# A change to a kernel

A Trainium2 kernel in raw Bass. Each change is traced through the code before it is run; then its result is given, and at the end why.

## The inputs

From the reference program:

~~~python
kernel_name = 'mk_dlrm_tower_d1_rec_r8_8e6c21'
~~~

The reference program's inputs, by name, type and shape:

~~~text
r_dense_features: float32 [2048, 128]
ids: int32 [2048, 26]
tbl_0: float32 [12500, 128]
tbl_1: float32 [1250, 128]
tbl_2: float32 [12500, 128]
tbl_3: float32 [125000, 128]
tbl_4: float32 [12500, 128]
tbl_5: float32 [12500, 128]
tbl_6: float32 [1000, 128]
tbl_7: float32 [1250, 128]
tbl_8: float32 [1250, 128]
tbl_9: float32 [1000, 128]
tbl_10: float32 [1250, 128]
tbl_11: float32 [12500, 128]
tbl_12: float32 [1250, 128]
tbl_13: float32 [12500, 128]
tbl_14: float32 [12500, 128]
tbl_15: float32 [1000, 128]
tbl_16: float32 [1000, 128]
tbl_17: float32 [1000, 128]
tbl_18: float32 [1000, 128]
tbl_19: float32 [12500, 128]
tbl_20: float32 [1000, 128]
tbl_21: float32 [1250, 128]
tbl_22: float32 [1000, 128]
tbl_23: float32 [1250, 128]
tbl_24: float32 [1250, 128]
tbl_25: float32 [1000, 128]
W_top1: float32 [607, 512]
b_top1: float32 [512]
W_top2: float32 [512, 256]
b_top2: float32 [256]
W_top3: float32 [256, 1]
~~~

## The kernel

This version passes the check below. Parts that the changes do not touch are left out, as marked.

~~~python
from collections import namedtuple
from contextlib import ExitStack
import concourse.bass as bass
from concourse import mybir
F32 = mybir.dt.float32
F32R = mybir.dt.float32r
I32 = mybir.dt.int32
ALU = mybir.AluOpType
ACT = mybir.ActivationFunctionType
P = 128
LOOKED_UP = (6, 9, 15, 16, 17, 18, 20, 22, 25)
GATHERED = tuple(f for f in range(26) if f not in LOOKED_UP)
FEATURES = 1 + len(GATHERED) + len(LOOKED_UP)
ROWS = 1 + len(GATHERED)
LOOKUPS = len(LOOKED_UP)
PAIRS = FEATURES * (FEATURES - 1) // 2
# ... lines 17 to 23 stand in the diff
TALL = GROUP * FEATURES
QUAD = 32
ACROSS = (GROUP - 1) * QUAD + QUAD - 4
TURN = BANK // P
TURNS = -(-ROWS // TURN)
UNIT = 8
UNITS = GROUPS // UNIT
COLS_TURNS = -(-LATER // TURN)
K_PAIRS = 3
PK = PAIRS // K_PAIRS
K1 = 1 + K_PAIRS
K_ROWS = 8
HOTS = LOOKUPS * K_ROWS
H1_SLOTS = 2
HOT_SLOTS = 4
ID_SLOTS = 2
ID_BANKS = 1
FIRST_TILES = (0, 1, TILES)
RING_ROWS = 44
# ... lines 43 to 93 stand in the diff
    first_pair, dense_again = D, D + PAIRS
    COLS_STEPS = (-(-COLS_TURNS // 2), COLS_TURNS // 2)
    with ExitStack() as ctx:
        def sb(name, shape, dt=F32):
            return ctx.enter_context(nc.sbuf_tensor(name, shape, dt))
        def sem(name):
            return ctx.enter_context(nc.semaphore(name))
        ident = sb("ident", [P, P])
# ... lines 102 to 105 left out
        w3_sb = sb("w3_sb", [P, N2])
        b1_sb = sb("b1_sb", [P, N1])
        b2_sb = sb("b2_sb", [P, N2])
# ... lines 109 to 112 left out
        index = sb("index", [P, tiles, 26], I32)
        rows = sb("rows", [P, RING_ROWS, D])
        turned = sb("turned", [P, 2, GROUPS, TALL])
        table_ids = sb("table_ids", [P, ID_SLOTS, CHUNK], I32)
        one_hot = sb("one_hot", [RK, HOT_SLOTS, CHUNK], F32R)
# ... lines 118 to 140 stand in the diff
        row_number = ctx.enter_context(nc.psum_tensor("row_number", [P, BANK], F32))
        late_bank = [ctx.enter_context(nc.psum_tensor(f"late_bank{i}", [P, BANK], F32)) for i in range(2)]
        ident_made = sem("ident_made")
        numbers_made = sem("numbers_made")
# ... lines 145 to 157 left out
        id_rows_loaded = sem("id_rows_loaded")
# ... lines 159 to 166 left out
        found_copied = sem("found_copied")
        first_placed = sem("first_placed")
        found_placed = sem("found_placed")
# ... lines 170 to 172 left out
        gram_copied = [sem(f"gram_copied{i}") for i in range(2)]
        cols_turned = sem("cols_turned")
        cols_copied = [sem(f"cols_copied{i}") for i in range(2)]
        pairs_turned = sem("pairs_turned")
        pairs_hi_made = sem("pairs_hi_made")
        pairs_split = sem("pairs_split")
        dense_hi_made = sem("dense_hi_made")
        dense_split = sem("dense_split")
        h1_summed = sem("h1_summed")
        h1_made = sem("h1_made")
        h1_hi_made = sem("h1_hi_made")
        h1_split = sem("h1_split")
        h1_used = sem("h1_used")
        h2_summed = sem("h2_summed")
        h2_made = sem("h2_made")
        y_summed = sem("y_summed")
        y_copied = sem("y_copied")
        y_turned = sem("y_turned")
        y_rows_copied = sem("y_rows_copied")
        stored = sem("stored")
        w1_rows = w1[first_pair:first_pair + PAIRS, :].rearrange("(k p) n -> p k n", p=PK)
        weight_loads = [
# ... lines 195 to 199 left out
            (b1_sb[:], b1),
            (b2_sb[:], b2),
        ]
        index_tiles = ids.rearrange("(n p) f -> p n f", p=P)
# ... lines 204 to 232 stand in the diff
            for g in turns:
                n = t * TURNS + g
                engine.wait_ge(dense_split, TILES + chunk.first + t - 1)
                engine.wait_ge(rows_turned, chunk.first * TURNS + n + 1)
                f0, f1 = turn_range(g)
                to = turned[:, t % 2].rearrange("p i (q f) -> p f q i", q=GROUP)
# ... lines 239 to 245 stand in the diff
            to = turned[:, t % 2].rearrange("p i (q f) -> p f q i", q=GROUP)[:, ROWS:FEATURES]
            of = looked_up[:, :, t * P:(t + 1) * P].rearrange("p s (q i) -> p s q i", q=GROUP)
            copy(to, of).then_inc(placed, 1)
        def wait_all_rows(engine, turns):
            for i in range(2):
# ... lines 251 to 259 stand in the diff
            elif chunk.n == 0:
                bank = late_bank[s % 2]
            else:
                bank = (spare_bank, *late_bank)[s % 3]
# ... lines 264 to 266 left out
        def height(k):
            return P if k == 0 else PK
        block = ctx.enter_context(nc.Block())
        @block.sync
        def _(sp):
            def load_dense(n):
                if n >= tiles:
                    return
                if n * ROWS >= RING_ROWS:
                    sp.wait_ge(rows_turned, turns_until(n * ROWS - RING_ROWS))
                sp.dma_start(rows[:, n * ROWS % RING_ROWS, :], dense_tiles[n]).then_inc(dense_loaded[n % RING_TILES], DMA)
            def load_ids(chunk, s):
                lookup = chunk.n * LOOKUPS + s
                sp.wait_ge(one_hot_made, max(lookup - ID_SLOTS + 1, LOOKUPS) * K_ROWS)
                sp.dma_start(table_ids[:, lookup % ID_SLOTS, 0:width(chunk)],
                             ids_t[LOOKED_UP[s], chunk.first * P:(chunk.first + chunk.tiles) * P].partition_broadcast(P)
                             ).then_inc(ids_loaded[s], DMA)
            def load_table(s):
                of = tables[LOOKED_UP[s]].rearrange("(p k) d -> p (k d)", k=K_ROWS)
                sp.dma_start(raw[s][0:SPREAD], of[0:SPREAD]).then_inc(table_loaded[s], DMA)
# ... lines 287 to 302 stand in the diff
            for s in range(1, LOOKUPS):
                load_table(s)
                if s == 4:
                    load_dense(1)
# ... lines 307 to 310 left out
            for chunk in CHUNKS[:-1]:
                following, ahead = CHUNKS[chunk.n + 1], chunk.first + RING_TILES
                load_ids(following, 0)
# ... lines 314 to 338 stand in the diff
            pool.iota(row_number_int[:], pattern=[[1, K_ROWS]], base=0, channel_multiplier=K_ROWS).then_inc(numbers_made, 1)
            pool.wait_ge(ident_made, 1)
            pool.affine_select(out=ident[:], in_=ident[:], compare_op=ALU.not_equal, fill=1.0, base=0,
# ... lines 342 to 354 left out
        def _(pe):
            def look_up(chunk, blocks):
                for n in blocks:
                    s, k = divmod(n, K_ROWS)
                    if k == 0 and s >= LATE:
                        wait_all_rows(pe, chunk.first * TURNS)
                    if k == 0 and found_before(chunk, s) >= 0:
                        pe.wait_ge(found_copied, (chunk.n + 1) * LOOKUPS + found_before(chunk, s) + 1)
                    if k == 0 and s == 1:
                        pe.wait_ge(y_copied, max(chunk.n, 1))
                    pe.wait_ge(one_hot_made, chunk.n * HOTS + n + 1)
                    hot = one_hot[:, n % HOT_SLOTS, 0:width(chunk)]
                    bank = found_bank(chunk, s)
                    pe.matmul(bank, table_hi[:, s, k, :], hot, start=k == 0, stop=False)
                    pe.matmul(bank, table_lo[:, s, k, :], hot, start=False, stop=k == K_ROWS - 1).then_inc(one_hot_used, 1)
# ... lines 370 to 384 left out
            def products(chunk, t, u):
# ... lines 386 to 392 left out
                pe.wait_ge(gram_copied[n % 2], UNITS + (chunk.first * UNITS + n) // 2)
                for k in range(UNIT):
                    for q in range(GROUP):
                        sample = turned[:, t % 2, u * UNIT + k, q * FEATURES:(q + 1) * FEATURES]
# ... lines 397 to 514 stand in the diff
                    pe.wait_ge(id_values_made, 1)
                if s >= ID_BANKS:
                    pe.wait_ge(ids_copied, s - ID_BANKS + 1)
# ... lines 518 to 528 left out
            pe.wait_ge(ids_copied, LOOKUPS)
            turn_rows(CHUNKS[0], 0, range(TURNS))
            pe.wait_ge(weights_loaded, len(weight_loads) * DMA)
            pe.wait_ge(w1_lo_made, K1)
# ... lines 533 to 539 stand in the diff
                for n in blocks:
                    s = n // K_ROWS
                    if n == K_ROWS - 1 and chunk.n > 0:
                        act.wait_ge(first_placed, chunk.n)
                        act.wait_ge(found_placed, chunk.first - chunk.n)
                    if n % K_ROWS == K_ROWS - 1:
# ... lines 546 to 618 stand in the diff
            act.sem_inc(y_copied, 1)
            def round_table(s):
                act.wait_ge(table_loaded[s], DMA)
                act.wait_ge(table_rest_loaded[s], DMA)
# ... lines 623 to 648 left out
            act.wait_ge(lo_made, LOOKUPS)
            copy_rows(act, CHUNKS[0], 0, (0, 2, 4))
            act.wait_ge(w2_lo_made, 1)
# ... lines 652 to 658 stand in the diff
                wide = width(chunk)
                for n in blocks:
                    s, k = divmod(n, K_ROWS)
# ... lines 662 to 670 left out
                    else:
                        last = nc.vector.tensor_tensor(hot, table_ids[0:RK, (chunk.n * LOOKUPS + s) % ID_SLOTS, 0:wide],
                                                       row_number[0:RK, k:k + 1].broadcast_to([RK, wide]), ALU.is_equal)
                    last.then_inc(one_hot_made, 1)
            def copy(to, of):
                return nc.vector.tensor_tensor(to, of, of, ALU.max)
            def split_dense(chunk, t):
                samples = slice(t * P, (t + 1) * P)
                dense_t = turned[:, t % 2].rearrange("p i (q f) -> p f q i", q=GROUP)[:, 0]
                hi, lo = (part[:, 0, samples].rearrange("p (q i) -> p q i", q=GROUP) for part in (input_hi, input_lo))
# ... lines 681 to 723 stand in the diff
            dve.wait_ge(id_rows_loaded, DMA)
            nc.vector.tensor_copy(id_values, id_rows).then_inc(id_values_made, 1)
            dve.wait_ge(numbers_made, 1)
            nc.vector.tensor_copy(row_number[0:RK, 0:K_ROWS], row_number_int[:]).then_inc(numbers_ready, 1)
# ... lines 728 to 744 left out
            for k in range(K1):
                dve.wait_ge(w1_hi_made, k + 1)
                nc.vector.tensor_tensor(w1_lo[0:height(k), k], w1_raw[0:height(k), k],
                                        w1_hi[0:height(k), k].bitcast(F32), ALU.subtract).then_inc(w1_lo_made, 1)
            dve.wait_ge(w1_lo_made, K1)
            dve.wait_ge(lo_made, LOOKUPS)
            place_found(dve, CHUNKS[0], 0)
# ... lines 752 to 758 stand in the diff
def _rows_by_slot(d):
    at = {}
    for a in range(FEATURES):
# ... lines 762 to 788 left out
~~~

## The check

Each version is built for the chip and then run in the instruction-level simulator with its race detector on. The run must end, and the outputs must be finite and agree with the reference within bounds. A version can fail by a data race, a semaphore race, a deadlock, NaN or inf, wrong values, a read of memory that it has not written, or a refusal by the build. The simulator fills memory that was never written with NaN and refuses most reads of bytes that still belong to an earlier tile. The race detector takes semaphore waits and drains, with what follows from them, as order. Queue order serves between TensorE's matmuls and transposes, except in the row-tile case below; on another engine it does not order a compute instruction's write after an earlier compute instruction's read, whatever the distance. It also counts as data races, when nothing orders them, two engines on one PSUM bank and 32-partition quadrant, reads included; two matmuls from different row tiles of one tiling mode into one bank and quadrant; and two Pool instructions in which different Q7 cores both read or both write the same 16 partitions, the cores being counted from each operand's start partition. A wait on an engine's compute instruction covers its earlier compute instructions. Most reads of SBUF or PSUM bytes last written under another tensor's name are refused, padding included.

## Change 1, to the kernel above

~~~diff
--- before.py
+++ after.py
@@ -17,7 +17,8 @@
 LATER = FEATURES - 1
 BANK = 512
 TILES = 4
-SIZES = (4, 4, 4, 4)
+CHUNK_COUNT = 4
+HALF = TILES // 2
 CHUNK = TILES * P
 GROUP = 4
 GROUPS = P // GROUP
@@ -43,51 +44,47 @@
 RING_TILES = 3
 LATE = 6
 LATE_BLOCKS = {("columns", 6): 4, ("pairs", 2): 4, **{("layer1", n): 4 for n in range(4)}}
-BLOCKS = {
-    2: {("unit", 0, 1): 6, ("unit", 0, 2): 6, ("unit", 0, 3): 6, ("unit", 1, 0): 7, ("unit", 1, 1): 7,
-        ("unit", 1, 2): 8, ("unit", 1, 3): 8, **LATE_BLOCKS},
-    4: {("unit", 0, 1): 2, ("unit", 0, 2): 3, ("unit", 0, 3): 3, **{("unit", 1, u): 4 for u in range(UNITS)},
-        **{("unit", t, u): 3 for t in (2, 3) for u in range(UNITS)}, **LATE_BLOCKS},
-}
-assert all(sum(blocks.values()) == HOTS and sum(n for step, n in blocks.items() if step[0] == "unit") == LATE * K_ROWS
-           for blocks in BLOCKS.values())
+BLOCKS = {("unit", 0, 1): 2, ("unit", 0, 2): 3, ("unit", 0, 3): 3, **{("unit", 1, u): 4 for u in range(UNITS)},
+          **{("unit", t, u): 3 for t in (2, 3) for u in range(UNITS)}, **LATE_BLOCKS}
+assert sum(BLOCKS.values()) == HOTS and sum(n for step, n in BLOCKS.items() if step[0] == "unit") == LATE * K_ROWS
+STEPS = ([("unit", t, u) for t in range(TILES) for u in range(UNITS)] + [("columns", g) for g in range(COLS_TURNS)]
+         + [("pairs", k) for k in range(K_PAIRS)] + [("layer1", n) for n in range(4)])
 LAYER2_AFTER = ((), (0,), (), (1, 2))
 DMA = 16
 SPREAD = 112
-Chunk = namedtuple("Chunk", "n first tiles")
-CHUNKS = [Chunk(n, sum(SIZES[:n]), tiles) for n, tiles in enumerate(SIZES)]
-def width(chunk):
-    return chunk.tiles * P
-def groups_in(chunk):
-    return chunk.tiles * GROUPS
-def steps_of(tiles):
-    return ([("unit", t, u) for t in range(tiles) for u in range(UNITS)] + [("columns", g) for g in range(COLS_TURNS)]
-            + [("pairs", k) for k in range(K_PAIRS)] + [("layer1", n) for n in range(4)])
+Part = namedtuple("Part", "n first tiles at")
+CHUNKS = [Part(n, n * TILES, TILES, 0) for n in range(CHUNK_COUNT)]
+LAST = CHUNKS[-1]
+EARLY = Part(LAST.n, LAST.first, HALF, 0)
+FINAL = Part(LAST.n + 1, LAST.first + HALF, HALF, HALF)
+PARTS = len(CHUNKS) + 1
+def width(part):
+    return part.tiles * P
+def groups_in(part):
+    return part.tiles * GROUPS
+def samples_of(part):
+    return slice(part.at * P, (part.at + part.tiles) * P)
 def offset(row):
     return row * FEATURES - row * (row + 1) // 2
 def turn_range(g):
     return g * TURN, min((g + 1) * TURN, ROWS)
-def turns_before(u, awaited):
-    if awaited and u >= UNITS - 1:
-        return range(TURNS - 1, TURNS - 1 + (u == UNITS))
+def turns_before(u):
     return range(-(-u * TURNS // UNITS), min(-(-(u + 1) * TURNS // UNITS), TURNS))
 def turns_until(row):
     return row // ROWS * TURNS + row % ROWS // TURN + 1
-def blocks_before(chunk, step):
-    steps = steps_of(chunk.tiles)
-    return sum(BLOCKS[chunk.tiles].get(before, 0) for before in steps[:steps.index(step)])
-def blocks_after(chunk, *step):
-    first = blocks_before(chunk, step)
-    return range(first, first + BLOCKS[chunk.tiles].get(step, 0))
-def hots_after(chunk, *step):
-    blocks = blocks_after(chunk, *step)
+def blocks_before(step):
+    return sum(BLOCKS.get(before, 0) for before in STEPS[:STEPS.index(step)])
+def blocks_after(*step):
+    return range(blocks_before(step), blocks_before(step) + BLOCKS.get(step, 0))
+def hots_after(*step):
+    blocks = blocks_after(*step)
     first = 0 if step == ("unit", 0, 0) else min(blocks.start + HOT_SLOTS, HOTS)
     return range(first, min(blocks.stop + HOT_SLOTS, HOTS))
 def dlrm_tower(nc, dense, ids, ids_t, tables, w1, b1, w2, b2, w3, out):
     B, D = dense.shape
     H1, H2 = w1.shape[1], w2.shape[1]
     N1, N2 = H1 // P, H2 // P
-    tiles = sum(SIZES)
+    tiles = CHUNK_COUNT * TILES
     RK = tables[LOOKED_UP[0]].shape[0] // K_ROWS
     assert D == P and PK * K_PAIRS == PAIRS and B == tiles * P
     assert all(tables[f].shape[0] == RK * K_ROWS for f in LOOKED_UP) and K_ROWS % HOT_SLOTS == 0
@@ -118,23 +115,26 @@
         looked_up = sb("looked_up", [P, LOOKUPS, CHUNK])
         input_hi = sb("input_hi", [P, K1, CHUNK], F32R)
         input_lo = sb("input_lo", [P, K1, CHUNK], F32R)
-        y = sb("y", [P, CHUNKS[-1].first])
+        y = sb("y", [P, LAST.first])
         gram = sb("gram", [P, TILES * GROUPS, LATER])
         h1_hi = sb("h1_hi", [P, H1_SLOTS, CHUNK], F32R)
         h1_lo = sb("h1_lo", [P, H1_SLOTS, CHUNK], F32R)
-        pairs = turned[:, (TILES - 1) % 2].rearrange("p i f -> p (i f)")[:, 0:GROUP * PAIRS].rearrange("p (q f) -> p q f", q=GROUP)
+        pairs_room = turned[:, (TILES - 1) % 2].rearrange("p i f -> p (i f)")[:, 0:GROUP * PAIRS]
         raw = [room[0:RK, n * K_ROWS * D:(n + 1) * K_ROWS * D]
                for room in (looked_up[:, 0:LOOKUPS - 2].rearrange("p s b -> p (s b)"), turned[:].rearrange("p a i f -> p (a i f)"))
                for n in range(room.shape[1] // (K_ROWS * D))][0:LOOKUPS]
         late_room = gram[:].rearrange("p a f -> p (a f)")
         h2 = late_room[:, 0:N2 * CHUNK].rearrange("p (n b) -> p n b", n=N2)
-        last_y = late_room[0:1, N2 * CHUNK:(N2 + 1) * CHUNK]
+        half_room = HALF * GROUPS * LATER
+        early_pairs_room = late_room[:, half_room:half_room + GROUP * PAIRS]
+        half_h2 = late_room[:, half_room:half_room + N2 * HALF * P].rearrange("p (n b) -> p n b", n=N2)
+        last_y = late_room[0:1, half_room + N2 * HALF * P:half_room + N2 * HALF * P + CHUNK]
         w1_raw = late_room[:, 0:K1 * H1].rearrange("p (k n) -> p k n", k=K1)
         w2_raw = late_room[:, K1 * H1:K1 * H1 + N1 * H2]
         w1_again = looked_up[:, LOOKUPS - 3, :]
-        y_rows = table_ids[0:CHUNKS[-1].first, 0, 0:P].bitcast(F32)
-        id_rows = table_ids[0:26, 0, 0:SIZES[0] * P]
-        id_values = table_ids[0:26, 1, 0:SIZES[0] * P].bitcast(F32)
+        y_rows = table_ids[0:LAST.first, 0, 0:P].bitcast(F32)
+        id_rows = table_ids[0:26, 0, 0:CHUNK]
+        id_values = table_ids[0:26, 1, 0:CHUNK].bitcast(F32)
         turn_bank = [ctx.enter_context(nc.psum_tensor(f"turn_bank{i}", [P, TURN, P], F32)) for i in range(2)]
         gram_bank = [ctx.enter_context(nc.psum_tensor(f"gram_bank{i}", [P, BANK], F32)) for i in range(2)]
         spare_bank = ctx.enter_context(nc.psum_tensor("spare_bank", [P, BANK], F32))
@@ -204,29 +204,43 @@
         dense_tiles = dense.rearrange("(n p) d -> n p d", p=P)
         free_bank = [bank[:] for bank in (*gram_bank, spare_bank)]
         whole_turn_bank = [turn_bank[i][:].rearrange("p f b -> p (f b)") for i in range(2)]
-        cols_bank = [*whole_turn_bank, *free_bank, whole_turn_bank[0], free_bank[0]]
-        pairs_bank = free_bank
+        whole_cols_bank = [*whole_turn_bank, *free_bank, whole_turn_bank[0], free_bank[0]]
+        half_cols_bank = [spare_bank[:], row_number[:], late_bank[1][:], *free_bank[0:2], spare_bank[:], row_number[:]]
+        whole_pairs_bank = free_bank
+        half_pairs_bank = [bank[:, 0:HALF * P] for bank in (gram_bank[1], spare_bank, row_number)]
         h1_bank = [late_bank[n % 2][:] for n in range(N1)]
-        h2_bank = [free_bank[2], free_bank[0]]
+        whole_h2_bank = [free_bank[2], free_bank[0]]
+        half_h2_bank = [spare_bank[:], row_number[:]]
         y_bank = late_bank[0][:, 0:TILES]
-        y_rows_bank = late_bank[1][0:CHUNKS[-1].first, 0:P]
+        y_rows_bank = late_bank[1][0:LAST.first, 0:P]
         last_y_bank = late_bank[0][0:1, :]
-        assert len(cols_bank) == COLS_TURNS and len(h2_bank) == N2 and len(LAYER2_AFTER) == N1
+        assert len(whole_cols_bank) == len(half_cols_bank) == COLS_TURNS and len(half_h2_bank) == N2 and len(LAYER2_AFTER) == N1
+        def pairs_of(part):
+            room = early_pairs_room if part is EARLY else pairs_room
+            return room[0:groups_in(part)].rearrange("p (q f) -> p q f", q=GROUP)
+        def cols_bank(part, g):
+            return (whole_cols_bank if part.tiles == TILES else half_cols_bank)[g][0:groups_in(part)]
+        def pairs_bank(part, k):
+            return (whole_pairs_bank if part.tiles == TILES else half_pairs_bank)[k][0:PK]
+        def h2_bank(part, n):
+            return (whole_h2_bank if part.tiles == TILES else half_h2_bank)[n][:, 0:width(part)]
+        def h2_of(part, n):
+            return h2[:, n] if part.tiles == TILES else half_h2[:, n]
         def copy_products(engine, chunk, n):
             mine = int(engine is nc.scalar)
             copy = nc.scalar.copy if mine else nc.vector.tensor_copy
             engine.wait_ge(gram_done, chunk.first * UNITS + n + 1)
             of = gram_bank[mine][0:ACROSS, 0:UNIT * LATER].rearrange("p (k f) -> p k f", k=UNIT)
-            copy(gram[0:ACROSS, n * UNIT:(n + 1) * UNIT, :], of).then_inc(gram_copied[mine], 1)
-        def copy_cols(engine, chunk, g):
+            room = n % (HALF * UNITS) if chunk is LAST else n
+            copy(gram[0:ACROSS, room * UNIT:(room + 1) * UNIT, :], of).then_inc(gram_copied[mine], 1)
+        def copy_cols(engine, part, g):
             copy = nc.scalar.copy if g % 2 else nc.vector.tensor_copy
-            high = groups_in(chunk)
             if g < 2:
-                engine.wait_ge(dense_split, TILES + chunk.first + chunk.tiles)
-            engine.wait_ge(cols_turned, chunk.n * COLS_TURNS + g + 1)
+                engine.wait_ge(dense_split, TILES + part.first + part.tiles)
+            engine.wait_ge(cols_turned, part.n * COLS_TURNS + g + 1)
             for i in range(g * TURN, min((g + 1) * TURN, LATER)):
-                of = cols_bank[g][0:high, i % TURN * P:(i % TURN + 1) * P].rearrange("p (q f) -> p q f", q=GROUP)
-                last = copy(pairs[0:high, :, offset(i):offset(i + 1)], of[:, :, i + 1:FEATURES])
+                of = cols_bank(part, g)[:, i % TURN * P:(i % TURN + 1) * P].rearrange("p (q f) -> p q f", q=GROUP)
+                last = copy(pairs_of(part)[:, :, offset(i):offset(i + 1)], of[:, :, i + 1:FEATURES])
             last.then_inc(cols_copied[g % 2], 1)
         def copy_rows(engine, chunk, t, turns):
             copy = nc.scalar.copy if engine is nc.scalar else nc.vector.tensor_copy
@@ -239,7 +253,8 @@
                 of = turn_bank[n % 2][:, 0:f1 - f0, :].rearrange("p f (q i) -> p f q i", q=GROUP)
                 copy(to[:, f0:f1], of).then_inc(rows_copied[n % 2], 1)
         def place_found(engine, chunk, t):
-            copy, placed = (nc.scalar.copy, found_placed) if engine is nc.scalar else (nc.vector.tensor_copy, first_placed)
+            copy = nc.scalar.copy if engine is nc.scalar else nc.vector.tensor_copy
+            placed = first_placed if t == 0 else found_placed
             engine.wait_ge(found_copied, (chunk.n + 2) * LOOKUPS)
             if t >= 2:
                 engine.wait_ge(gram_done, (chunk.first + t - 1) * UNITS)
@@ -251,9 +266,9 @@
                 if (turns + 1 - i) // 2 > 0:
                     engine.wait_ge(rows_copied[i], (turns + 1 - i) // 2)
         def id_bank(s):
-            return spare_bank[0:RK, 0:width(CHUNKS[0])]
+            return spare_bank[0:RK, 0:CHUNK]
         def id_slot(s):
-            return looked_up[0:RK, LOOKUPS - 2 + (s + 1) % 2, 0:width(CHUNKS[0])]
+            return looked_up[0:RK, LOOKUPS - 2 + (s + 1) % 2, 0:CHUNK]
         def found_bank(chunk, s):
             if s >= LATE:
                 bank = whole_turn_bank[(s + 1) % 2]
@@ -287,16 +302,16 @@
                 sp.dma_start(raw[s][SPREAD:RK], of[SPREAD:RK]).then_inc(table_rest_loaded[s], DMA)
             def store_rows():
                 sp.wait_ge(y_rows_copied, 1)
-                sp.dma_start(out[0:CHUNKS[-1].first * P, :].rearrange("(n p) o -> n (p o)", p=P), y_rows).then_inc(stored, DMA)
-            def store_last(chunk):
-                sp.wait_ge(y_copied, chunk.n + 2)
-                sp.dma_start(out[chunk.first * P:(chunk.first + chunk.tiles) * P, :].rearrange("b n -> n b"),
-                             last_y[:, 0:width(chunk)]).then_inc(stored, DMA)
+                sp.dma_start(out[0:LAST.first * P, :].rearrange("(n p) o -> n (p o)", p=P), y_rows).then_inc(stored, DMA)
+            def store_half(part):
+                sp.wait_ge(y_copied, part.n + 2)
+                sp.dma_start(out[part.first * P:(part.first + part.tiles) * P, :].rearrange("b n -> n b"),
+                             last_y[:, samples_of(part)]).then_inc(stored, DMA)
             def load_index(i):
                 first, end = [*FIRST_TILES, tiles][i:i + 2]
                 sp.dma_start(index[:, first:end, :], index_tiles[:, first:end, :]).then_inc(index_loaded[i], DMA)
             load_index(0)
-            sp.dma_start(id_rows, ids_t[:, 0:width(CHUNKS[0])]).then_inc(id_rows_loaded, DMA)
+            sp.dma_start(id_rows, ids_t[:, 0:CHUNK]).then_inc(id_rows_loaded, DMA)
             load_table(0)
             load_dense(0)
             load_index(1)
@@ -314,25 +329,20 @@
                 load_ids(following, 1)
                 load_dense(ahead)
                 load_ids(following, 2)
-                if chunk.tiles == 2:
-                    load_ids(following, 3)
-                    load_dense(ahead + 1)
-                    load_ids(following, 4)
-                    load_ids(following, 5)
-                else:
-                    load_dense(ahead + 1)
-                    load_ids(following, 3)
-                    load_ids(following, 4)
-                    load_dense(ahead + 2)
-                    load_ids(following, 5)
-                    load_dense(ahead + 3)
+                load_dense(ahead + 1)
+                load_ids(following, 3)
+                load_ids(following, 4)
+                load_dense(ahead + 2)
+                load_ids(following, 5)
+                load_dense(ahead + 3)
                 for s in range(LATE, LOOKUPS):
                     load_ids(following, s)
-            for n in range(CHUNKS[-1].first + RING_TILES, tiles):
+            for n in range(LAST.first + RING_TILES, tiles):
                 load_dense(n)
             store_rows()
-            store_last(CHUNKS[-1])
-            sp.wait_ge(stored, 2 * DMA)
+            store_half(EARLY)
+            store_half(FINAL)
+            sp.wait_ge(stored, 3 * DMA)
         @block.gpsimd
         def _(pool):
             pool.memset(ident[:], 0.0).then_inc(ident_made, 1)
@@ -397,118 +407,155 @@
                         last = pe.matmul(gram_bank[n % 2][q * QUAD:q * QUAD + FEATURES, k * LATER:(k + 1) * LATER],
                                          sample, sample[:, 0:LATER], start=True, stop=True)
                 last.then_inc(gram_done, 1)
-            def turn_products(chunk, g, more):
-                high = groups_in(chunk)
+            def turn_products(part, g):
                 if g == 0:
                     for i in range(2):
-                        pe.wait_ge(gram_copied[i], UNITS + (chunk.first + chunk.tiles) * UNITS // 2)
-                if more and cols_bank[g] is free_bank[2]:
-                    pe.wait_ge(found_copied, (chunk.n + 2) * LOOKUPS + LATE - 2)
-                if g >= COLS_TURNS - 2:
-                    pe.wait_ge(cols_copied[0], chunk.n * COLS_STEPS[0] + g - (COLS_TURNS - 2) + 1)
+                        pe.wait_ge(gram_copied[i], UNITS + (part.first + part.tiles) * UNITS // 2)
+                if part.tiles == TILES:
+                    if g == 2 and part is not LAST:
+                        pe.wait_ge(found_copied, (part.n + 2) * LOOKUPS + LATE - 2)
+                    if g >= COLS_TURNS - 2:
+                        pe.wait_ge(cols_copied[0], part.n * COLS_STEPS[0] + g - (COLS_TURNS - 2) + 1)
+                else:
+                    if g == 0:
+                        pe.wait_ge(y_rows_copied, 1)
+                    if g >= COLS_TURNS - 2:
+                        pe.wait_ge(cols_copied[g - (COLS_TURNS - 2)], part.n * COLS_STEPS[g - (COLS_TURNS - 2)] + 1)
                 for i in range(g * TURN, min((g + 1) * TURN, LATER)):
-                    last = pe.transpose(cols_bank[g][0:high, i % TURN * P:i % TURN * P + ACROSS], gram[0:ACROSS, 0:high, i],
-                                        ident[0:ACROSS, 0:ACROSS])
+                    last = pe.transpose(cols_bank(part, g)[:, i % TURN * P:i % TURN * P + ACROSS],
+                                        gram[0:ACROSS, 0:groups_in(part), i], ident[0:ACROSS, 0:ACROSS])
                 last.then_inc(cols_turned, 1)
-            def turn_pairs(chunk, k):
-                high = groups_in(chunk)
+            def turn_pairs(part, k):
+                high = groups_in(part)
                 if k == 0:
                     for i in range(2):
-                        pe.wait_ge(cols_copied[i], (chunk.n + 1) * COLS_STEPS[i])
-                to = pairs_bank[k][0:PK, 0:width(chunk)].rearrange("p (t q i) -> p q t i", q=GROUP, i=GROUPS)
+                        pe.wait_ge(cols_copied[i], (part.n + 1) * COLS_STEPS[i])
+                to = pairs_bank(part, k).rearrange("p (t q i) -> p q t i", q=GROUP, i=GROUPS)
                 for q in range(GROUP):
-                    last = pe.transpose(to[:, q], pairs[0:high, q, k * PK:(k + 1) * PK], ident[0:high, 0:high])
+                    last = pe.transpose(to[:, q], pairs_of(part)[:, q, k * PK:(k + 1) * PK], ident[0:high, 0:high])
                 last.then_inc(pairs_turned, 1)
-            def add_layer1(chunk, n, k):
-                p, cols, wide = height(k), slice(n * P, (n + 1) * P), width(chunk)
+            def add_layer1(part, n, k):
+                p, cols = height(k), slice(n * P, (n + 1) * P)
                 for w, x in ((w1_hi, input_hi), (w1_hi, input_lo), (w1_lo, input_hi)):
-                    last = pe.matmul(h1_bank[n][:, 0:wide], w[0:p, k, cols], x[0:p, k, 0:wide],
+                    last = pe.matmul(h1_bank[n][:, 0:width(part)], w[0:p, k, cols], x[0:p, k, samples_of(part)],
                                      start=k == 0 and x is input_hi and w is w1_hi, stop=k == K1 - 1 and w is w1_lo)
                 return last
-            def dense_ahead(chunk, n, more):
+            def dense_ahead(part, n):
                 if n == 0:
-                    pe.wait_ge(dense_split, TILES + chunk.first + chunk.tiles)
-                    pe.wait_ge(y_copied, chunk.n + 1)
-                if more:
-                    pe.wait_ge(found_copied, (chunk.n + 2) * LOOKUPS + LATE - 1 + n)
-                add_layer1(chunk, n, 0)
-            def layer1(chunk, n):
+                    pe.wait_ge(dense_split, TILES + part.first + part.tiles)
+                    pe.wait_ge(y_copied, part.n + 1)
+                if part.tiles == TILES:
+                    pe.wait_ge(found_copied, (part.n + 2) * LOOKUPS + LATE - 1 + n)
+                elif n == 1:
+                    pe.wait_ge(cols_copied[0], part.n * COLS_STEPS[0] + 2)
+                add_layer1(part, n, 0)
+            def layer1(part, n):
                 if n >= 2:
-                    pe.wait_ge(h1_split, chunk.n * N1 + n - 1)
+                    pe.wait_ge(h1_split, part.n * N1 + n - 1)
                 for k in range(int(n < 2), K1):
                     if n == 0:
-                        pe.wait_ge(pairs_split, chunk.n * K_PAIRS + k)
-                    last = add_layer1(chunk, n, k)
+                        pe.wait_ge(pairs_split, part.n * K_PAIRS + k)
+                    last = add_layer1(part, n, k)
                 last.then_inc(h1_summed, 1)
-            def layer2(chunk, k):
-                wide = width(chunk)
-                pe.wait_ge(h1_split, chunk.n * N1 + k + 1)
+            def layer2(part, k):
+                wide = width(part)
+                pe.wait_ge(h1_split, part.n * N1 + k + 1)
                 for n in range(N2):
                     for w, x in ((w2_hi, h1_hi), (w2_hi, h1_lo), (w2_lo, h1_hi)):
-                        last = pe.matmul(h2_bank[n][:, 0:wide], w[:, k, n * P:(n + 1) * P], x[:, k % H1_SLOTS, 0:wide],
+                        last = pe.matmul(h2_bank(part, n), w[:, k, n * P:(n + 1) * P], x[:, k % H1_SLOTS, 0:wide],
                                          start=k == 0 and x is h1_hi and w is w2_hi, stop=k == N1 - 1 and w is w2_lo)
                     if k == N1 - 1:
                         last.then_inc(h2_summed, 1)
                     elif n == N2 - 1:
                         last.then_inc(h1_used, 1)
-            def layer3(chunk):
-                pe.wait_ge(h2_made, (chunk.n + 2) * N2)
-                for t in range(chunk.tiles):
+            def layer3(part):
+                pe.wait_ge(h2_made, (part.n + 2) * N2)
+                for t in range(part.tiles):
                     for k in range(N2):
-                        last = pe.matmul(y_bank[:, t:t + 1], h2[:, k, t * P:(t + 1) * P], w3_sb[:, k:k + 1],
+                        last = pe.matmul(y_bank[:, t:t + 1], h2_of(part, k)[:, t * P:(t + 1) * P], w3_sb[:, k:k + 1],
                                          start=k == 0, stop=k == N2 - 1)
                 last.then_inc(y_summed, 1)
-            def last_layer3(chunk):
-                wide = width(chunk)
+            def half_layer3(part):
                 for k in range(N2):
-                    pe.wait_ge(h2_made, (chunk.n + 1) * N2 + k + 1)
-                    last = pe.matmul(last_y_bank[:, 0:wide], w3_sb[:, k:k + 1], h2[:, k, 0:wide], start=k == 0, stop=k == N2 - 1)
+                    pe.wait_ge(h2_made, (part.n + 1) * N2 + k + 1)
+                    last = pe.matmul(last_y_bank[:, 0:width(part)], w3_sb[:, k:k + 1], h2_of(part, k), start=k == 0, stop=k == N2 - 1)
                 last.then_inc(y_summed, 1)
-            def turn_outputs(chunk):
-                pe.wait_ge(y_copied, chunk.n + 1)
+            def turn_outputs():
+                pe.wait_ge(y_copied, LAST.n + 1)
                 pe.transpose(y_rows_bank, y[:], ident[:]).then_inc(y_turned, 1)
             def work_off(chunk, following):
-                more = following is not None
-                for t in range(chunk.tiles):
-                    awaited = not more and t == chunk.tiles - 2
+                for t in range(TILES):
                     for u in range(UNITS):
-                        if t + 1 < chunk.tiles:
-                            turn_rows(chunk, t + 1, turns_before(u, awaited))
+                        if t + 1 < TILES:
+                            turn_rows(chunk, t + 1, turns_before(u))
                         products(chunk, t, u)
-                        if more:
-                            look_up(following, blocks_after(chunk, "unit", t, u))
-                        elif t == 0 and u == UNITS - 1:
-                            turn_outputs(chunk)
-                    if awaited:
-                        turn_rows(chunk, t + 1, turns_before(UNITS, awaited))
-                dense_ahead(chunk, 0, more)
+                        look_up(following, blocks_after("unit", t, u))
+                dense_ahead(chunk, 0)
                 for g in range(COLS_TURNS):
-                    turn_products(chunk, g, more)
-                    if more:
-                        if g == COLS_TURNS - 1:
-                            pe.wait_ge(cols_copied[1], chunk.n * COLS_STEPS[1] + 1)
-                        look_up(following, blocks_after(chunk, "columns", g))
+                    turn_products(chunk, g)
+                    if g == COLS_TURNS - 1:
+                        pe.wait_ge(cols_copied[1], chunk.n * COLS_STEPS[1] + 1)
+                    look_up(following, blocks_after("columns", g))
                 for k in range(K_PAIRS):
                     turn_pairs(chunk, k)
-                    if more:
-                        look_up(following, blocks_after(chunk, "pairs", k))
-                if not more:
-                    pe.wait_ge(y_rows_copied, 1)
-                dense_ahead(chunk, 1, more)
+                    look_up(following, blocks_after("pairs", k))
+                dense_ahead(chunk, 1)
                 for n in range(N1):
                     layer1(chunk, n)
-                    if more:
-                        look_up(following, blocks_after(chunk, "layer1", n))
+                    look_up(following, blocks_after("layer1", n))
                     for k in LAYER2_AFTER[n]:
                         layer2(chunk, k)
-                if more:
-                    turn_rows(following, 0, range(0, 2))
+                turn_rows(following, 0, range(0, 2))
                 layer2(chunk, N1 - 1)
-                if more:
-                    turn_rows(following, 0, range(2, TURNS))
-                    layer3(chunk)
-                else:
-                    last_layer3(chunk)
+                turn_rows(following, 0, range(2, TURNS))
+                layer3(chunk)
+            def work_off_last():
+                for t in range(HALF):
+                    for u in range(UNITS):
+                        turn_rows(LAST, t + 1, turns_before(u))
+                        products(LAST, t, u)
+                    if t == 0:
+                        turn_outputs()
+                turn_rows(LAST, 3, (0,))
+                dense_ahead(EARLY, 0)
+                for g in range(COLS_TURNS):
+                    turn_products(EARLY, g)
+                pe.wait_ge(cols_copied[1], EARLY.n * COLS_STEPS[1] + 2)
+                products(LAST, 2, 0)
+                for k in range(K_PAIRS):
+                    turn_pairs(EARLY, k)
+                turn_rows(LAST, 3, (1,))
+                pe.wait_ge(pairs_split, EARLY.n * K_PAIRS + 1)
+                products(LAST, 2, 1)
+                dense_ahead(EARLY, 1)
+                layer1(EARLY, 0)
+                turn_rows(LAST, 3, (2,))
+                layer1(EARLY, 1)
+                products(LAST, 2, 2)
+                layer2(EARLY, 0)
+                layer1(EARLY, 2)
+                turn_rows(LAST, 3, (3,))
+                products(LAST, 2, 3)
+                layer2(EARLY, 1)
+                layer1(EARLY, 3)
+                layer2(EARLY, 2)
+                layer2(EARLY, 3)
+                turn_rows(LAST, 3, (4,))
+                half_layer3(EARLY)
+                for u in range(UNITS):
+                    products(LAST, 3, u)
+                dense_ahead(FINAL, 0)
+                for g in range(COLS_TURNS):
+                    turn_products(FINAL, g)
+                for k in range(K_PAIRS):
+                    turn_pairs(FINAL, k)
+                dense_ahead(FINAL, 1)
+                for n in range(N1):
+                    layer1(FINAL, n)
+                    for k in LAYER2_AFTER[n]:
+                        layer2(FINAL, k)
+                layer2(FINAL, N1 - 1)
+                half_layer3(FINAL)
             def spread_ids(s):
                 if s == 0:
                     pe.wait_ge(ident_made, 2)
@@ -533,7 +580,7 @@
             pe.wait_ge(w2_lo_made, 1)
             for chunk in CHUNKS[:-1]:
                 work_off(chunk, CHUNKS[chunk.n + 1])
-            work_off(CHUNKS[-1], None)
+            work_off_last()
         @block.scalar
         def _(act):
             def copy_found(chunk, blocks):
@@ -546,73 +593,95 @@
                         act.wait_ge(one_hot_used, (chunk.n + 1) * HOTS + n + 1)
                         bank = found_bank(chunk, s)
                         nc.scalar.copy(looked_up[:, s, 0:width(chunk)], bank).then_inc(found_copied, 1)
-            def copy_pairs(chunk, k):
-                wide = width(chunk)
-                act.wait_ge(pairs_turned, chunk.n * K_PAIRS + k + 1)
-                nc.scalar.copy(input_hi[0:PK, 1 + k, 0:wide], pairs_bank[k][0:PK, 0:wide]).then_inc(pairs_hi_made, 1)
-            def relu1(chunk, n):
-                wide = width(chunk)
+            def copy_pairs(part, k):
+                act.wait_ge(pairs_turned, part.n * K_PAIRS + k + 1)
+                nc.scalar.copy(input_hi[0:PK, 1 + k, samples_of(part)], pairs_bank(part, k)).then_inc(pairs_hi_made, 1)
+            def relu1(part, n):
+                wide = width(part)
                 if n >= H1_SLOTS:
-                    act.wait_ge(h1_used, chunk.n * (N1 - 1) + n - H1_SLOTS + 1)
-                act.wait_ge(h1_summed, chunk.n * N1 + n + 1)
+                    act.wait_ge(h1_used, part.n * (N1 - 1) + n - H1_SLOTS + 1)
+                act.wait_ge(h1_summed, part.n * N1 + n + 1)
                 for to, made in ((h1_hi[:, n % H1_SLOTS, 0:wide], h1_hi_made), (h1_bank[n][:, 0:wide], h1_made)):
                     nc.scalar.activation(to, h1_bank[n][:, 0:wide], ACT.Relu, bias=b1_sb[:, n:n + 1]).then_inc(made, 1)
-            def relu2(chunk, n):
-                wide = width(chunk)
-                act.wait_ge(h2_summed, chunk.n * N2 + n + 1)
-                nc.scalar.activation(h2[:, n, 0:wide], h2_bank[n][:, 0:wide], ACT.Relu,
-                                     bias=b2_sb[:, n:n + 1]).then_inc(h2_made, 1)
+            def relu2(part, n):
+                act.wait_ge(h2_summed, part.n * N2 + n + 1)
+                nc.scalar.activation(h2_of(part, n), h2_bank(part, n), ACT.Relu, bias=b2_sb[:, n:n + 1]).then_inc(h2_made, 1)
             def copy_output_rows():
                 act.wait_ge(one_hot_made, len(CHUNKS) * HOTS)
                 act.wait_ge(y_turned, 1)
                 nc.scalar.copy(y_rows, y_rows_bank).then_inc(y_rows_copied, 1)
-            def copy_output(chunk, last):
-                act.wait_ge(y_summed, chunk.n + 1)
-                if last:
-                    nc.scalar.copy(last_y[:, 0:width(chunk)], last_y_bank[:, 0:width(chunk)]).then_inc(y_copied, 1)
+            def copy_output(part):
+                act.wait_ge(y_summed, part.n + 1)
+                if part.tiles < TILES:
+                    nc.scalar.copy(last_y[:, samples_of(part)], last_y_bank[:, 0:width(part)]).then_inc(y_copied, 1)
                 else:
-                    nc.scalar.copy(y[:, chunk.first:chunk.first + chunk.tiles], y_bank[:, 0:chunk.tiles]).then_inc(y_copied, 1)
+                    nc.scalar.copy(y[:, part.first:part.first + part.tiles], y_bank[:, 0:part.tiles]).then_inc(y_copied, 1)
             def work_off(chunk, following):
-                more = following is not None
-                for t in range(chunk.tiles):
-                    awaited = not more and t == chunk.tiles - 2
+                for t in range(TILES):
                     for u in range(UNITS):
-                        if u == 0 and t == chunk.tiles - 2:
-                            place_found(act, chunk, chunk.tiles - 1)
-                            if more:
-                                copy_found(following, range(blocks_before(chunk, ("unit", t, 0))))
-                        if t + 1 < chunk.tiles:
-                            copy_rows(act, chunk, t + 1, turns_before(u, awaited))
+                        if u == 0 and t == TILES - 2:
+                            place_found(act, chunk, TILES - 1)
+                            copy_found(following, range(blocks_before(("unit", t, 0))))
+                        if t + 1 < TILES:
+                            copy_rows(act, chunk, t + 1, turns_before(u))
                         if u % 2:
                             copy_products(act, chunk, t * UNITS + u)
-                        if u == 1 and t < chunk.tiles - 2:
+                        if u == 1 and t < TILES - 2:
                             place_found(act, chunk, t + 1)
-                        if more and t >= chunk.tiles - 2:
-                            copy_found(following, blocks_after(chunk, "unit", t, u))
-                        if not more and t == 0 and u == UNITS - 1:
-                            copy_output_rows()
-                    if awaited:
-                        copy_rows(act, chunk, t + 1, turns_before(UNITS, awaited))
+                        if t >= TILES - 2:
+                            copy_found(following, blocks_after("unit", t, u))
                 for g in range(COLS_TURNS):
                     if g % 2:
                         copy_cols(act, chunk, g)
-                    if more:
-                        copy_found(following, blocks_after(chunk, "columns", g))
+                    copy_found(following, blocks_after("columns", g))
                 for k in range(K_PAIRS):
                     copy_pairs(chunk, k)
-                    if more:
-                        copy_found(following, blocks_after(chunk, "pairs", k))
+                    copy_found(following, blocks_after("pairs", k))
                 for n in range(N1):
                     relu1(chunk, n)
-                    if more:
-                        copy_found(following, blocks_after(chunk, "layer1", n))
-                if more:
-                    copy_rows(act, following, 0, (0,))
+                    copy_found(following, blocks_after("layer1", n))
+                copy_rows(act, following, 0, (0,))
                 for n in range(N2):
                     relu2(chunk, n)
-                if more:
-                    copy_rows(act, following, 0, (2, 4))
-                copy_output(chunk, not more)
+                copy_rows(act, following, 0, (2, 4))
+                copy_output(chunk)
+            def work_off_last():
+                for t in range(HALF):
+                    for u in range(UNITS):
+                        copy_rows(act, LAST, t + 1, [g for g in turns_before(u) if g % 2 == 0])
+                        if u % 2:
+                            copy_products(act, LAST, t * UNITS + u)
+                        if u == 1 and t == 0:
+                            place_found(act, LAST, 1)
+                    if t == 0:
+                        copy_output_rows()
+                copy_rows(act, LAST, 3, (0,))
+                for g in range(1, COLS_TURNS, 2):
+                    copy_cols(act, EARLY, g)
+                for k in range(K_PAIRS):
+                    copy_pairs(EARLY, k)
+                copy_products(act, LAST, 2 * UNITS + 1)
+                relu1(EARLY, 0)
+                copy_rows(act, LAST, 3, (2,))
+                relu1(EARLY, 1)
+                relu1(EARLY, 2)
+                copy_products(act, LAST, 2 * UNITS + 3)
+                relu1(EARLY, 3)
+                for n in range(N2):
+                    relu2(EARLY, n)
+                copy_rows(act, LAST, 3, (4,))
+                copy_output(EARLY)
+                for u in range(1, UNITS, 2):
+                    copy_products(act, LAST, 3 * UNITS + u)
+                for g in range(1, COLS_TURNS, 2):
+                    copy_cols(act, FINAL, g)
+                for k in range(K_PAIRS):
+                    copy_pairs(FINAL, k)
+                for n in range(N1):
+                    relu1(FINAL, n)
+                for n in range(N2):
+                    relu2(FINAL, n)
+                copy_output(FINAL)
             act.sem_inc(found_copied, LOOKUPS)
             act.sem_inc(gram_copied[1], UNITS)
             act.sem_inc(h2_made, N2)
@@ -652,7 +721,7 @@
             act.wait_ge(w1_lo_made, K1)
             for chunk in CHUNKS[:-1]:
                 work_off(chunk, CHUNKS[chunk.n + 1])
-            work_off(CHUNKS[-1], None)
+            work_off_last()
         @block.vector
         def _(dve):
             def one_hots(chunk, blocks):
@@ -681,43 +750,69 @@
                 copy(hi, dense_t).then_inc(dense_hi_made, 1)
                 dve.wait_ge(dense_hi_made, chunk.first + t + 1)
                 nc.vector.tensor_tensor(lo, dense_t, hi.bitcast(F32), ALU.subtract).then_inc(dense_split, 1)
-            def split_pairs(chunk, k):
-                wide = width(chunk)
-                dve.wait_ge(pairs_hi_made, chunk.n * K_PAIRS + k + 1)
-                nc.vector.tensor_tensor(input_lo[0:PK, 1 + k, 0:wide], pairs_bank[k][0:PK, 0:wide],
-                                        input_hi[0:PK, 1 + k, 0:wide].bitcast(F32), ALU.subtract).then_inc(pairs_split, 1)
-            def split_h1(chunk, n):
-                wide = width(chunk)
-                dve.wait_ge(h1_hi_made, chunk.n * N1 + n + 1)
-                dve.wait_ge(h1_made, chunk.n * N1 + n + 1)
+            def split_pairs(part, k):
+                of, samples = pairs_bank(part, k), samples_of(part)
+                dve.wait_ge(pairs_hi_made, part.n * K_PAIRS + k + 1)
+                nc.vector.tensor_tensor(input_lo[0:PK, 1 + k, samples], of, input_hi[0:PK, 1 + k, samples].bitcast(F32),
+                                        ALU.subtract).then_inc(pairs_split, 1)
+            def split_h1(part, n):
+                wide = width(part)
+                dve.wait_ge(h1_hi_made, part.n * N1 + n + 1)
+                dve.wait_ge(h1_made, part.n * N1 + n + 1)
                 nc.vector.tensor_tensor(h1_lo[:, n % H1_SLOTS, 0:wide], h1_bank[n][:, 0:wide],
                                         h1_hi[:, n % H1_SLOTS, 0:wide].bitcast(F32), ALU.subtract).then_inc(h1_split, 1)
             def work_off(chunk, following):
-                more = following is not None
-                for t in range(chunk.tiles):
+                for t in range(TILES):
                     for u in range(UNITS):
                         if u % 2 == 0:
                             copy_products(dve, chunk, t * UNITS + u)
                         if u + 1 == UNITS:
                             split_dense(chunk, t)
-                        if more:
-                            one_hots(following, hots_after(chunk, "unit", t, u))
+                        one_hots(following, hots_after("unit", t, u))
                 for g in range(COLS_TURNS):
                     if g % 2 == 0:
                         copy_cols(dve, chunk, g)
-                    if more:
-                        one_hots(following, hots_after(chunk, "columns", g))
+                    one_hots(following, hots_after("columns", g))
                 for k in range(K_PAIRS):
                     split_pairs(chunk, k)
-                    if more:
-                        one_hots(following, hots_after(chunk, "pairs", k))
+                    one_hots(following, hots_after("pairs", k))
                 for n in range(N1):
-                    if more:
-                        one_hots(following, hots_after(chunk, "layer1", n))
+                    one_hots(following, hots_after("layer1", n))
                     split_h1(chunk, n)
-                if more:
-                    place_found(dve, following, 0)
-                    copy_rows(dve, following, 0, (1, 3))
+                place_found(dve, following, 0)
+                copy_rows(dve, following, 0, (1, 3))
+            def work_off_last():
+                for t in range(HALF):
+                    for u in range(UNITS):
+                        copy_rows(dve, LAST, t + 1, [g for g in turns_before(u) if g % 2])
+                        if u % 2 == 0:
+                            copy_products(dve, LAST, t * UNITS + u)
+                        if u == 1 and t == 1:
+                            place_found(dve, LAST, 2)
+                    split_dense(LAST, t)
+                for g in range(0, COLS_TURNS, 2):
+                    copy_cols(dve, EARLY, g)
+                copy_products(dve, LAST, 2 * UNITS)
+                for k in range(K_PAIRS):
+                    split_pairs(EARLY, k)
+                copy_rows(dve, LAST, 3, (1,))
+                place_found(dve, LAST, 3)
+                split_h1(EARLY, 0)
+                split_h1(EARLY, 1)
+                copy_products(dve, LAST, 2 * UNITS + 2)
+                split_h1(EARLY, 2)
+                copy_rows(dve, LAST, 3, (3,))
+                split_dense(LAST, 2)
+                split_h1(EARLY, 3)
+                copy_products(dve, LAST, 3 * UNITS)
+                split_dense(LAST, 3)
+                copy_products(dve, LAST, 3 * UNITS + 2)
+                for g in range(0, COLS_TURNS, 2):
+                    copy_cols(dve, FINAL, g)
+                for k in range(K_PAIRS):
+                    split_pairs(FINAL, k)
+                for n in range(N1):
+                    split_h1(FINAL, n)
             dve.sem_inc(gram_copied[0], UNITS)
             dve.sem_inc(one_hot_used, HOTS)
             dve.sem_inc(dense_split, TILES)
@@ -752,7 +847,7 @@
             copy_rows(dve, CHUNKS[0], 0, (1, 3))
             for chunk in CHUNKS[:-1]:
                 work_off(chunk, CHUNKS[chunk.n + 1])
-            work_off(CHUNKS[-1], None)
+            work_off_last()
 _TABLES = [f"tbl_{i}" for i in range(26)]
 _INS = ["r_dense_features", "ids", *_TABLES, "W_top1", "b_top1", "W_top2", "b_top2", "W_top3"]
 _BY_PARTITION = ("b_top1", "b_top2", "W_top3")
~~~

### Trace

1. Hunks in order.
 - Constants: `SIZES` becomes `CHUNK_COUNT`; `BLOCKS` is one table; parts `EARLY` (n 3, first 12, 2 tiles, at 0) and `FINAL` (n 4, first 14, 2 tiles, at 2).
 - Views: `early_pairs_room`, `half_h2` and `last_y` in `gram`'s upper half; `half_cols_bank`, `half_pairs_bank`, `half_h2_bank`.
 - `copy_products` folds `room` modulo 8 for LAST; `place_found` picks its semaphore by t.
 - SP: two half stores, `stored` to 48.
 - PE, ACT, DVE: helpers take a part; `work_off_last` is hand-ordered.

2. Sizes. FEATURES 27, ROWS 18, TURNS 5, UNITS 4, LATER 26, COLS_TURNS 7, COLS_STEPS (4, 3), PAIRS 351, PK 117. BLOCKS: units 8 + 16 + 24 = 48 = LATE*K_ROWS, late 4 + 4 + 16 = 24, total 72 = HOTS. Both assertions hold.

3. `gram` holds 128*26 = 3328 words. `half_room` = 1664; early pairs take 1664..3068; `half_h2` (N2 = 2) 1664..2176; `last_y` 2176..2688. LAST's `room` is 0..7, so words 0..1664. Nothing runs over the end, and tile 2's products never touch the early pairs.

4. Does tile 2's copy overwrite gram that EARLY's transposes still read? DVE's `copy_products(dve, LAST, 8)` waits gram_done 57. PE increments that in `products(LAST, 2, 0)`, after all seven `turn_products(EARLY, g)`. A wait on a PE instruction covers the earlier ones, so this closes.

5. Full chunks. The spare-bank wait moved: `cols_bank[g] is free_bank[2]` was g = 4 (turn0, turn1, gram0, gram1, spare), and is now `g == 2`. It waits for found_copied (n+2)*9+4. Does ACT reach that without these columns? ACT copies blocks 0..47 (s 0..5) during the units, before its column copies. The earlier wait is satisfiable and still covers g = 4.

6. EARLY's column banks: spare, row_number, late1, gram0, gram1, spare, row_number. At g = 0 PE waits `y_rows_copied`. ACT makes that after `one_hot_made` 288, after every found copy and after reading late1. This frees row_number, spare and late1. gram_copied wait: 4 + 14*4//2 = 32; supply 4 + 24 + 4 = 32. g = 5 waits cols_copied[0] 13 (g = 0, spare); g = 6 waits cols_copied[1] 10 (g = 1, row_number). All reuses are guarded.

7. `products(LAST, 2, 0)` enters gram0, which held column turn 3. `cols_copied[1]` is waited to 11: 9 from three chunks plus g = 1 and 3. Then `turn_pairs` waits for every column. Pair bank 0 is gram1; `products(LAST, 2, 1)` waits pairs_split 10, which follows both the ACT and the DVE reads. h2 uses spare and row_number after `layer1(EARLY, 0)` waits pairs_split 12. late0 holds the layer-1 partial sum from `dense_ahead(EARLY, 0)`, and no column bank is late0, so no start flag clears it.

8. late1 serves column turn 2 and then h1 bank 1. `dense_ahead(EARLY, 1)` waits cols_copied[0] 14, so g = 2 is copied. FINAL's turn 2 comes after `layer2(EARLY, 3)` waited h1_split 16, hence after the last read of late1. `half_layer3(EARLY)` writes late0 after h1 bank 2 was split; `dense_ahead(FINAL, 0)` waits y_copied 5, which is EARLY's output.

9. `turned`. Tile 2 rows go to slot 0: dense_split 17 (tile 0 split), and rows_turned follows products of tile 0. Tile 3 goes to slot 1 with dense_split 18 and a turn after products of tile 1. EARLY's pairs are in `gram`, so slot 1 is free for tile 3. FINAL's pairs overwrite slot 1: cols_turned follows products of tile 3, and g < 2 waits dense_split 20. Closed on both engines.

10. Two engines now increment rows_copied[i]. Tile 1: ACT local n = 5, 7, 9 (bank 1), DVE 6, 8 (bank 0). Tile 2: ACT 10, 12, 14, DVE 11, 13. Tile 3: ACT 15, 17, 19, DVE 16, 18. Can two increments to one semaphore be unordered? Each copy waits rows_turned of its own turn, and that turn must wait for the same bank's previous copy. The waits inside `turn_rows` are left out; if they guard the bank, the handoff is serial.

11. found_placed now comes from ACT (tile 1) and DVE (tiles 2, 3). Could DVE's come first? Before `place_found(dve, LAST, 2)` DVE runs `copy_products(dve, LAST, 4)`, waiting gram_done 53, the first products of tile 1. Those need tile 1 placed; that PE wait is left out but is the use of the count. `place_found` for 2 and 3 also wait gram_done 52 and 56, tiles 0 and 1 finished.

12. Split of tiles 2 and 3. `split_dense` has no wait before `copy(hi, dense_t)`. For tile 2 DVE has passed gram_done 57; for tile 3, gram_done 61 through `copy_products(dve, LAST, 12)`. Both follow PE's use of complete rows. They write `input_hi` samples 256..512, which EARLY (0..256) does not read.

13. Deadlock through the interleave.
 - PE: layer1 0, turn 2, layer1 1, products 2.2, layer2 0, layer1 2, turn 3, products 2.3, layer2 1, layer1 3.
 - ACT: relu 0, rows 2, relu 1, relu 2 (needs layer2 0), products 2.3, relu 3 (needs layer2 1).
 - DVE: rows 1, place 3, split 0, split 1, products 2.2, split 2, rows 3, dense 2, split 3.
 - Turn 3 needs row copy 1, already past on DVE. `products(2, 2)` needs gram_copied[0] 33, given by copy 2.0. `products(2, 3)` needs ACT's copy 2.1, before relu 0. Turn 4 needs row copy 2 on ACT. Row copy 4 on ACT follows relu2, and PE issues turn 4 before `half_layer3`. No cycle appears.

14. FINAL counters: h1_used 13 for relu 2 (12 after EARLY), h2_summed 9 and 10, h2_made 11 and 12, gram_copied 36 = 4 + 32. y_copied reaches 1 + 3 + 2 = 6; the stores wait 5 and 6. `half_h2` is rewritten only after h2_summed, behind EARLY's layer 3. The stores read disjoint halves of `last_y`, and `stored` is waited only at its full 48.

15. Operands. `gram[0:124, 0:64, i]` transposes to [64, 124]; columns read reach 96 + 26 = 122, so all are written. Pairs [64, 117] transpose to [117, 64] with a 64-wide identity, all from row 0. Gap rows in the gram banks keep earlier contents of the same tensor. In the changed lines DVE and ACT touch PSUM in fp32 only, and each narrowed bank keeps its tensor's name.

16. No fault follows from the printed lines. The riskiest new access is tile 2's products entering gram0 and gram1 while EARLY is unfinished; `pe.wait_ge(cols_copied[1], EARLY.n * COLS_STEPS[1] + 2)` and the pairs_split wait close it. The residue is the unprinted waits in `turn_rows` and `products` for the shared counters. The forecast is a pass.

Verdict before the run: it passes the check (chance of passing: 83 in 100).

### Result

The version passed the check. It also gave the right result on a Trainium2 chip.

## Why change 1 passed

A near version failed with a data race:

~~~text
PsumBankConflict: PSUM bank conflict (core 0): Activation READ(spare_bank) and the earlier PE WRITE(spare_bank) both use PSUM bank 4, partitions 0-31, and nothing orders them: the earlier instruction is PE instruction #3075 and engine Activation is only synchronized with PE instructions through #3071.
Prior Instruction I-4883 :  PE Matmult out=[dt.float32@spare_bank_set+352:[[512, 117], [128, 2], [1, 32]]] in=[dt.float32@ident_set:[[128, 64], [1, 64]], dt.float32@gram_set+2834:[[3328, 64], [1, 117]]] start_tensor_calc=True stop_tensor_calc=True is_transpose=True tile_size=(64, 128) tile_position=(0, 0)  update:S[pairs_turned]++1
[cut]
~~~

From that version to this one:

~~~diff
--- before.py
+++ after.py
@@ -208,5 +208,5 @@
         half_cols_bank = [spare_bank[:], row_number[:], late_bank[1][:], *free_bank[0:2], spare_bank[:], row_number[:]]
         whole_pairs_bank = free_bank
-        half_pairs_bank = [spare_bank[:, 0:HALF * P], spare_bank[:, HALF * P:], row_number[:, 0:HALF * P]]
+        half_pairs_bank = [bank[:, 0:HALF * P] for bank in (gram_bank[1], spare_bank, row_number)]
         h1_bank = [late_bank[n % 2][:] for n in range(N1)]
         whole_h2_bank = [free_bank[2], free_bank[0]]
@@ -526,4 +526,5 @@
                     turn_pairs(EARLY, k)
                 turn_rows(LAST, 3, (1,))
+                pe.wait_ge(pairs_split, EARLY.n * K_PAIRS + 1)
                 products(LAST, 2, 1)
                 dense_ahead(EARLY, 1)
~~~

The tight place is the half-width pair transposes. PE runs `turn_pairs(EARLY, k)` for k = 0, 1, 2 with no wait between them, while ACT's `copy_pairs` waits only for `pairs_turned` of its own k. Neighbouring k therefore need different PSUM banks, and `half_pairs_bank` gives them gram_bank[1], spare_bank and row_number.

The near version put k = 0 and k = 1 in the two halves of spare_bank. Its message fits that. The PE write at +352 is 256 + 96, and its input gram+2834 is 1664 + 3*351 + 117, so it is the q = 3 transpose of k = 1. ACT was synchronized through PE #3071, four instructions before #3075, which is the end of k = 0. The ACT read is likely `copy_pairs(EARLY, 0)`. The columns are disjoint, but the check's rule (two engines on one bank and 32-partition quadrant, reads included) counts it. The Trainium skill's PSUM page states the same collision for the chip.

Moving k = 0 to gram_bank[1] creates a new reuse: `products(LAST, 2, 1)` writes that bank. `pe.wait_ge(pairs_split, EARLY.n * K_PAIRS + 1)` waits for 10. That follows DVE's read, which itself waits for `pairs_hi_made` from ACT's read. Dropping that wait alone is not run.

The trace in hindsight. The forecast was right. Step 7 decided it: it placed pair bank 0 in gram1 and found the wait for pairs_split 10 covering both readers. It did not ask whether successive k share a bank, the point on which the near version failed; the three distinct banks close that. Steps 10, 11 and 13 leaned on left-out waits in `turn_rows` and `products`. The pass settles for this schedule that the shared `rows_copied` and `found_placed` counts raise no semaphore race and that the hand-made order does not deadlock. The separate chip run gave the right result.

To carry over. When narrowed tiles let several PE outputs fit one PSUM bank, check by bank and quadrant, not by column, whether PE writes the next piece while ACT or DVE still reads the last. When a piece moves to another bank, check the wait before that bank's next writer.
